# A change to a kernel

A Trainium2 kernel in raw Bass. Each change is traced through the code before it is run; then its result is given, and at the end why.

## The inputs

From the reference program:

~~~python
kernel_name = 'mk_decoder_preln_d1_seqx_r4_ae3bd0'
~~~

The reference program's inputs, by name, type and shape:

~~~text
x: float32 [8, 256, 256]
ctx_1024: float32 [8, 77, 256]
mask_BxSxS2_bk1: bool [8, 256, 77]
L0_attn_W_q: float32 [256, 256]
L0_attn_W_k: float32 [256, 256]
L0_attn_W_v: float32 [256, 256]
L0_attn_W_o: float32 [256, 256]
L0_xattn_W_Q: float32 [256, 1024]
L0_xattn_W_K: float32 [256, 1024]
L0_xattn_W_V: float32 [256, 1024]
L0_xattn_W_O: float32 [1024, 256]
L0_ffn_W_fc: float32 [1024, 256]
L0_ffn_b_fc: float32 [1024]
L0_ffn_A_fc: float32 [16, 256]
L0_ffn_B_fc: float32 [1024, 16]
L0_ffn_W_proj: float32 [256, 1024]
L0_ffn_b_proj: float32 [256]
L0_ffn_A_proj: float32 [16, 1024]
L0_ffn_B_proj: float32 [256, 16]
~~~

## The kernel

This version passes the check below. Parts that the changes do not touch are left out, as marked.

~~~python
from contextlib import ExitStack
import numpy as np
import concourse.bass as bass
from concourse import mybir
P = 128
F32 = mybir.dt.float32
F32R = mybir.dt.float32r
BF16 = mybir.dt.bfloat16
U8 = mybir.dt.uint8
ALU = mybir.AluOpType
ACT = mybir.ActivationFunctionType
AX_X = mybir.AxisListType.X
RMAX = bass.bass_isa.ReduceOp.max
EPS = 1e-5
QMAX = 127.0
ROUND = 12582912.0
NEG = -float(2.0 ** 100)
LORA_SCALE = 2.0
def decoder_layer(nc, x, ctxT, mask, wqT, wkT, wvT, woT, wQT, wK, wV, wO, wfcT, bfc, Afc, BfcT,
                  wpjT, bpj, Apj, BpjT, cos, sin, out):
    NB, T, D = x.shape
    QT = T // P
    KD = D // P
    H = 16
    DH = D // H
    HH = H // 2
    HI = DH // 2
    S2 = mask.shape[2]
    XD = wK.shape[1]
    XM = XD // P
    DX = XD // H
    R = Afc.shape[1]
    F = wfcT.shape[1]
    FM = F // P
    PAIR = 2 * S2
    QUAD = 4 * S2
    ROWS2 = H * S2
    W = 256
    STK = 3 * DH
    SX = 64
    SQ = SX - 2
    SCALE = float(DH) ** -0.5
    XSCALE = float(DX) ** -0.5
    with ExitStack() as ctx:
        def sb(name, shape, dt=F32):
            return ctx.enter_context(nc.sbuf_tensor(name, shape, dt))
        def sem(name):
            return ctx.enter_context(nc.semaphore(name))
        bank = ctx.enter_context(nc.psum_tensor("banks", [P, 8, 512], F32))
        def halves(b, w=W):
            return bank[:, b, :].rearrange("p (a n) -> p a n", n=w)
        ident = sb("ident", [P, P])
        ident_bf = sb("ident_bf", [P, P], BF16)
        causal_qk = sb("causal_qk", [P, 2, P], BF16)
        cos_t = sb("cos_t", [P, T])
# ... lines 56 to 58 left out
        def pair(name, shape):
            return sb(name + "_hi", shape, F32R), sb(name + "_lo", shape, F32R)
        low_shapes = {"wqkv": [P, KD, 3 * D], "wo": [P, KD, D], "wo2": [P, XM, D],
                      "wfc": [P, KD, F], "wpj": [P, FM, D], "hid": [P, FM, T], "ck": [P, KD, ROWS2]}
        with ExitStack() as before:
            raws, raws_hi = ({name: before.enter_context(nc.sbuf_tensor(name + part, [P, int(np.prod(shape[1:]))], F32))
# ... lines 65 to 80 left out
        rc_a = sb("rc_a", [P, QT, H])
        q_stack = sb("q_stack", [P, HH, T], F32R)
        k_stack = sb("k_stack", [P, HH, T], F32R)
        v_aug = sb("v_aug", [P, QT, H, 32])
        probs = sb("probs", [P, 8, 3 * P])
        tcos = probs[:, 0:4, :].rearrange("p a b -> p (a b)")[:, 0:2 * T].rearrange("p (j t) -> p j t", j=2)
        tsin = probs[:, 4:8, :].rearrange("p a b -> p (a b)")[:, 0:2 * T].rearrange("p (j t) -> p j t", j=2)
        mneg = sb("mneg", [P, 2, 2, HH])
        mneg_s = sb("mneg_s", [P, QT, 2, 2, HH], F32R)
        mnegT = sb("mnegT", [32, T], F32R)
        x1 = [sb(f"x1_{r}", [P, QT, D]) for r in range(2)]
# ... lines 92 to 103 left out
        LOAD = KD * XD
        with ExitStack() as before:
            kT_place = before.enter_context(nc.sbuf_tensor("kT", [P, 4 * NB * S2], F32R))
# ... lines 107 to 115 left out
        NS = NB * S2
        HS = NS // 2
        VT = -(-NS // P)
# ... lines 119 to 124 left out
        FS = len(fold_slots)
        FOLDS = XM * KD
# ... lines 127 to 135 left out
        ck_dram = nc.dram_tensor("ck_dram", [P, KD, XM, NB, PAIR], F32, kind="Internal").ap()
        rot_dram = nc.dram_tensor("rot_dram", [2, 2, 2, P, T], F32, kind="Internal").ap()
        v2_dram = nc.dram_tensor("v2_dram", [NS, XD], F32, kind="Internal").ap()
        block = ctx.enter_context(nc.Block())
        trig_ld, const_ld, const_ok = sem("trig_ld"), sem("const_ld"), sem("const_ok")
        q_zero, v2_zero, rows_zero = sem("q_zero"), sem("v2_zero"), sem("rows_zero")
        weights = ("qkv", "ctx", "wk", "wv", "wo", "fc", "pj", "wo2", "wq")
# ... lines 143 to 159 left out
        rot_st, stack_ld, shift_ld = sem("rot_st"), [sem(f"stack_ld{half}") for half in range(2)], sem("shift_ld")
        s_ps, s_max = sem("s_ps"), sem("s_max")
        m_split, mT_ps, mT_ok = sem("m_split"), sem("mT_ps"), sem("mT_ok")
        st_ps, p_ok, pv_ps, causal_ok = sem("st_ps"), sem("p_ok"), sem("pv_ps"), sem("causal_ok")
# ... lines 164 to 177 left out
        def shifted_banks(a, g):
            ring = (0,) if a < 3 else (0, 5)
            return len(ring), ring[g % len(ring)]
        def last_element(b):
            return b == NB - 1
        def norm_index(b, n):
            return 2 * b + n if b < NB - 2 else 2 * (NB - 2) + 2 * n + b - (NB - 2)
        def turned_bank(b, n):
            return 7 if n else 0 if last_element(b) else 3
        def scores2_bank(b):
            return 1 if last_element(b) else 3
        def output2_bank(b):
            return 0 if last_element(b) else 7
        def hidden_bank(b, g):
            return 3 + g % 2 if b == NB - 2 else 3 + g
        def normed(b):
            return xaT if last_element(b) else xbT
        def cross_weights(b):
            return probs[:].rearrange("p h n -> p (h n)")[:, 0:4 * T].rearrange("p (h t) -> p h t", t=T) \
                if last_element(b) else p2T
        def elements(first, step, drain):
            def run(eng):
                first()
                for b in range(1, NB - 2):
                    step(b + 2, b, b + 3 if b < NB - 3 else None, b + 4 if b < NB - 4 else None)
                drain()
            return run
        STACK_DMAS = 8
# ... lines 206 to 212 left out
        def folded(i, half):
            return fold_slots[i % FS][:, half * NS:(half + 1) * NS].rearrange("p (b a s) -> p b a s", a=2, s=S2)
# ... lines 215 to 217 left out
        def raw_half(b, k, h):
            if not last_element(b):
                return ck_raw[:, k, 2 * h * QUAD:2 * (h + 1) * QUAD]
            place = rot_f[k][:, 0:2 * QUAD] if h else stacks_f[k][:, ROWS2:ROWS2 + 2 * QUAD]
            return place.bitcast(F32)
        def ck_low(b, k, g):
            at = slice(g % 2 * QUAD, (g % 2 + 1) * QUAD)
            if last_element(b):
                return (rot_f[k][:, 0:2 * QUAD] if g > 1 else stacks_f[k][:, ROWS2:ROWS2 + 2 * QUAD])[:, at]
            return ck[1][:, k, g * QUAD:(g + 1) * QUAD]
        def ck_high(b, k, g):
            return (stacks_f[k] if last_element(b) else ck[0][:, k])[:, g * QUAD:(g + 1) * QUAD]
        RAW_DMAS = [3, 1, 1, 1, 1, 1, 1, 1, 1]
        def load_raw(eng, k, *views):
            for dst, src in views:
                eng.dma_start(dst, src).then_inc(w_ld[k], 16)
        def tiles(k, n):
            return raw_of[k].rearrange("p (k n) -> p k n", n=n)
        def rows(w):
            return w.rearrange("(k p) n -> p k n", p=P)
        @block.sync
        def _(sp):
            def first_input():
                sp.dma_start(x_in[:], x[0].rearrange("(q p) d -> p q d", p=P)).then_inc(x_ld, 16)
# ... lines 242 to 254 left out
            def trig_tables():
                sp.dma_start(cos_t[:], cos).then_inc(trig_ld, 16)
                sp.dma_start(sin_t[:], sin).then_inc(trig_ld, 16)
            def biases():
                sp.dma_start(bfc_t[:], bfc).then_inc(const_ld, 16)
                sp.dma_start(bpj_t[:], bpj.broadcast_to([P, D])).then_inc(const_ld, 16)
            def lora_columns():
                sp.dma_start(up_raw[:], Afc.rearrange("(k p) r -> p k r", p=P)).then_inc(lora_ld, 16)
                sp.wait_ge(rows_zero, 1)
                sp.dma_start(x2[0:R, 1, :], BpjT).then_inc(lora_ld, 16)
            def store_folded(m, k):
                i = KD * m + k
                sp.wait_ge(fold_ok[k], 2 * m + 2)
                sp.dma_start(ck_dram[:, k, m].rearrange("p b n -> p (b n)"), fold_slots[i % FS]).then_inc(fold_st[i % FS], 16)
            def load_x(n):
                sp.wait_ge(xn_a_ok, n)
                sp.sem_inc(waited_sp, 1)
                sp.dma_start(x_in[:], x[n].rearrange("(q p) d -> p q d", p=P)).then_inc(x_ld, 16)
            def store_rotated(n):
                for half in range(2):
                    sp.wait_ge(stack_ld[half], 16 * STACK_DMAS * n)
                    sp.sem_inc(waited_sp, 1)
                for w in range(2):
                    for piece, done in ((0, rot_hi), (1, rot_lo)):
                        sp.wait_ge(done, 2 * n + w + 1)
                        sp.sem_inc(waited_sp, 1)
                        sp.dma_start(rot_dram[w, piece].rearrange("j x t -> x j t"),
                                     rot_s[piece][:, w].bitcast(F32)).then_inc(rot_st, 16)
            def stacks(n, half):
# ... lines 284 to 288 left out
                if not (n == 0):
                    sp.wait_ge(st_ps, HH * (n - 1) + HH // 2 * (half + 1))
                    sp.sem_inc(waited_sp, 1)
                part = slice(half * HH // 2, (half + 1) * HH // 2)
                for w, (stack, pieces, one) in enumerate(((q_stack, 0, 2 * DH), (k_stack, DH, 0))):
                    rows = rot_dram[w].rearrange("c j (i g p) t -> p (c j i) g t", g=HH, p=2)
                    for p in range(2):
                        at = 64 * p + pieces
                        sp.dma_start(stack[at:at + 2 * DH, part, :].bitcast(F32),
                                     rows[p, :, part]).then_inc(stack_ld[half], 16)
                        at = 64 * p + one
                        sp.dma_start(stack[at:at + DH, part, :].bitcast(F32),
                                     rows[p, 0:DH, part]).then_inc(stack_ld[half], 16)
            def residual_input(a):
                if a >= 2:
                    sp.wait_ge(x2_ok, a - 1)
                    sp.sem_inc(waited_sp, 1)
                sp.dma_start(x1[a % 2][:], x[a].rearrange("(q p) d -> p q d", p=P)).then_inc(xres_ld[a % 2], 16)
            def shifts(a):
                sp.wait_ge(mT_ok, a + 1)
                sp.sem_inc(waited_sp, 1)
                for p in range(2):
                    sp.dma_start(q_stack[64 * p + SQ:64 * p + SX, :, :].bitcast(F32),
                                 mnegT[p * H:(p + 1) * H, :].bitcast(F32)).then_inc(shift_ld, 16)
            def context(b):
# ... lines 314 to 319 left out
                if last_element(b):
                    sp.wait_ge(st_ps, HH * NB)
                    sp.sem_inc(waited_sp, 1)
                    sp.wait_ge(rot_st, 16 * 4 * NB)
# ... lines 324 to 331 left out
            def context_values(b):
                if b == 0:
                    sp.wait_ge(v2_zero, 1)
                sp.wait_ge(c2_ps, 4 * b)
                sp.sem_inc(waited_sp, 1)
                sp.dma_start(v2w[0:S2], v2_dram.rearrange("(b s) n -> b s n", s=S2)[b]).then_inc(v2_ld, 16)
# ... lines 338 to 393 left out
            def step(a, b, n, m):
                A, N, M = (e is not None for e in (a, n, m))
# ... lines 396 to 409 left out
            def drain():
                context(7)
                context_values(7)
            elements(first, step, drain)(sp)
        @block.gpsimd
        def _(pool):
            pool.memset(ident[:], 0.0)
            pool.memset(causal_qk[:], 0.0).then_inc(const_ok, 1)
            pool.wait_ge(const_ok, 1)
            pool.affine_select(out=ident[:], in_=ident[:], compare_op=ALU.not_equal, fill=1.0, base=0,
                               pattern=[[-1, P]], channel_multiplier=1).then_inc(const_ok, 1)
            pool.affine_select(out=causal_qk[:, 1, :], in_=causal_qk[:, 1, :], compare_op=ALU.is_ge, fill=NEG, base=0,
                               pattern=[[-1, P]], channel_multiplier=1).then_inc(const_ok, 1)
            pool.wait_ge(const_ok, 2)
            pool.tensor_copy(ident_bf[:], ident[:]).then_inc(const_ok, 1)
            pool.memset(x2[:, 1, :], 0.0).then_inc(rows_zero, 1)
            pool.memset(half_a[:], -0.5)
            pool.memset(v_aug[:], 0.0).then_inc(const_ok, 1)
            pool.wait_ge(const_ok, 5)
            pool.memset(v_aug[:, :, :, DH:DH + 1], 1.0).then_inc(const_ok, 1)
            pool.memset(k_stack[:].bitcast(F32), 1.0).then_inc(const_ok, 1)
            def lora_rows():
                pool.memset(up_a[:].bitcast(F32), 0.0).then_inc(up_zero, 1)
                pool.memset(raws_hi["wpj"][:], 0.0).then_inc(up_zero, 1)
                pool.wait_ge(up_zero, 2)
                pool.dma_start(lora_a[0:R, :], Apj).then_inc(lora_rows_ld, 16)
                for group in range(4):
                    pool.dma_start(lora_b[32 * group:32 * group + R, :], BfcT).then_inc(lora_rows_ld, 16)
            def store_values(t):
                rows_t = min(P, NS - t * P)
                pool.wait_ge(vx_ok, 2 * t + 2)
                pool.dma_start(v2_dram[t * P:t * P + rows_t, :], v_stage[t][0:rows_t]).then_inc(vx_st, 16)
            def split_lo(k):
                pool.wait_ge(w_hi[k], 1)
                pool.tensor_tensor(split_to[k][1], raw_of[k], split_to[k][0].bitcast(F32),
                                   ALU.subtract).then_inc(w_lo[k], 1)
            def context_keys(b, g):
                pool.wait_ge(ck_hi, 4 * b + g + 1)
                for k in range(KD):
                    raw = raw_half(b, k, g // 2)[:, g % 2 * QUAD:(g % 2 + 1) * QUAD]
                    last = pool.tensor_tensor(ck_low(b, k, g), raw, ck_high(b, k, g).bitcast(F32), ALU.subtract)
                last.then_inc(ck_lo, 1)
            def rotate(a, w):
                pool.wait_ge(trig, 2 * a + w + 1)
                if w == 0 and not (a < 2):
                    pool.wait_ge(ut_ps, a - 1)
                pool.tensor_tensor(rot[:, w, 0, :], tcos[:, 0, :], tsin[:, 1, :], ALU.subtract)
                pool.tensor_tensor(rot[:, w, 1, :], tcos[:, 1, :], tsin[:, 0, :], ALU.add).then_inc(rot_ok, 1)
                pool.wait_ge(rot_hi, 2 * a + w + 1)
                pool.wait_ge(rot_ok, 2 * a + w + 1)
                if w == 0 and not (a == 0):
                    pool.wait_ge(rot_st, 16 * 4 * a)
                pool.tensor_tensor(rot_s[1][:, w], rot[:, w], rot_s[0][:, w].bitcast(F32),
                                   ALU.subtract).then_inc(rot_lo, 1)
            def inverse_deviation(rs, ve_ok, rs_ok, n):
                pool.wait_ge(ve_ok, n + 1)
                pool.tensor_tensor(rs[:], rs[:], half_a[:], ALU.pow).then_inc(rs_ok, 1)
            def normalise(b, g):
                pool.wait_ge(rc2_ok, 4 * b + g + 1)
                pool.tensor_tensor(sc2[g % 2], sc2[g % 2],
                                   rc2[:, g % 2].rearrange("p q a -> p q a ()").broadcast_to([P, QT, 4, S2]),
                                   ALU.mult).then_inc(nrm_ok, 1)
            def causal(a, g):
                pool.wait_ge(p_ok, HH * a + g + 1)
                pool.sem_inc(waited_pool, 1)
                n = 2 * g % 8
                for h in (n, n + 1):
                    diagonal = probs[:, h, 0:2 * P].rearrange("p (c n) -> p c n", n=P)
                    last = pool.affine_select(out=diagonal, in_=diagonal, compare_op=ALU.is_ge, fill=0.0, base=0,
                                              pattern=[[0, 2], [1, P]], channel_multiplier=-1)
                last.then_inc(causal_ok, 1)
            def residual_bias(b):
                if b == 0:
                    pool.wait_ge(const_ld, 16 * 2)
                pool.wait_ge(x2_ok, b + 1)
                pool.wait_ge(y_ok, b)
                for q in range(QT):
                    last = pool.tensor_tensor(x2b[:, q, :], x2[:, q, :], bpj_t[:], ALU.add)
                last.then_inc(x2b_ok, 1)
            def store_result(b):
                pool.wait_ge(y_ok, b + 1)
                pool.dma_start(out[b].rearrange("(q p) d -> p q d", p=P), y).then_inc(y_st, 16)
# ... lines 492 to 557 left out
            def step(a, b, n, m):
                A, N, M = (e is not None for e in (a, n, m))
# ... lines 560 to 604 left out
                store_result(6)
                residual_bias(7)
                store_result(7)
            elements(first, step, drain)(pool)
            pool.wait_ge(y_st, 16 * NB)
        @block.tensor
        def _(pe):
            def product(dst, w, x_, first, last, **kw):
                pe.matmul(dst, w[0], x_[0], start=first, stop=False, **kw)
                pe.matmul(dst, w[0], x_[1], start=False, stop=False, **kw)
                return pe.matmul(dst, w[1], x_[0], start=False, stop=last, **kw)
            def both(pr, *index):
                return [v[index] for v in pr]
            def keys(m):
                if m == 0:
                    pe.wait_ge(w_lo[CTX_W], 1)
                    pe.wait_ge(w_lo[WK_W], 1)
                else:
                    pe.wait_ge(fold_ok[0], 2 * m - 1)
                at = 3 + 2 * ((5 * m - 2) % 2) if m else 3
                for half in range(2):
                    for k in range(KD):
                        mm = product(bank[:, at + half, 0:HS], both(wk2, slice(None), k, slice(m * P, m * P + P)),
                                     both(ctx_s, slice(None), k, slice(half * HS, (half + 1) * HS)),
                                     k == 0, k == KD - 1)
                mm.then_inc(kx_ps, 1)
            def fold(m, k):
                if m == 0 and k == 0:
                    pe.wait_ge(w_lo[WQ_W], 1)
                if k == 0:
                    pe.wait_ge(kx_hi, m + 1)
                    pe.wait_ge(kx_lo, m + 1)
                for half in range(2):
                    if k == 0:
                        if m > 0:
                            pe.wait_ge(fold_ok[1], 2 * m - 1 + half)
                        at = 3 + 2 * ((5 * m + 1 + half) % 2)
                    else:
                        if half == 0:
                            pe.wait_ge(fold_ok[0], 2 * m + 2)
                        elif m + 1 < XM:
                            pe.wait_ge(kx_hi, m + 2)
                            pe.wait_ge(kx_lo, m + 2)
                        at = 3 + 2 * ((5 * m + 4 + half) % 2)
                    for first_, last_, i, j in ((True, False, 0, 0), (False, False, 0, 1), (False, True, 1, 0)):
                        for p in range(2):
                            rows = slice(64 * p, 64 * p + DX)
                            mm = pe.matmul(bank[:, at + p, 0:HS], wq2[i][rows, m, k * P:(k + 1) * P],
                                           kT[m % 2][j][rows, half * HS:(half + 1) * HS], start=first_, stop=last_,
                                           skip_group_check=True)
                    mm.then_inc(fold_ps, 1)
            def values2(t):
                if t == 0:
                    pe.wait_ge(w_lo[WV_W], 1)
                    for k in range(KD):
                        pe.wait_ge(fold_ok[k], 2 * XM)
                rows = min(P, NS - t * P)
                for half in range(2):
                    n = 2 * t + half
                    if n >= 4:
                        pe.wait_ge(vx_ok, n - 3)
                    for k in range(KD):
                        mm = product(bank[0:rows, 3 + n % 4, :], both(ctx_s, slice(None), k, slice(t * P, t * P + rows)),
                                     both(wfc, slice(None), k, slice(half * 512, (half + 1) * 512)),
                                     k == 0, k == KD - 1)
                    mm.then_inc(vx_ps, 1)
            def gather_largest(n):
                pe.wait_ge(wmax_ok[n], 1)
                if n == 0:
                    pe.wait_ge(lora_add, 4)
                pe.transpose(bank[0:32, 7, 0:P], wmax[:, n, 0:1].broadcast_to([P, 32]), ident[:]).then_inc(wmax_ps[n], 1)
            def spread_largest(n):
                pe.wait_ge(wmax_ok[n], 2)
                pe.transpose(bank[:, 7, 0:32], wmax[0:32, n, 1:2].broadcast_to([32, P]), ident[0:32, 0:32]).then_inc(wmax_ps[n], 1)
            def lora_down(c):
                if c == 0:
                    pe.wait_ge(wstep[1], 1)
                    pe.wait_ge(lora_ld, 16 * 2)
                    pe.wait_ge(lora_rows_ld, 16 * 5)
                else:
                    pe.wait_ge(lora_add, c)
                for j in range(2):
                    m = 2 * c + j
                    mm = pe.matmul(bank[:, 7, j * D:(j + 1) * D], lora_a[:, m * P:(m + 1) * P], x2[:, 1, :],
                                   start=True, stop=True)
                mm.then_inc(down_ps, 1)
            def transpose_a(a):
                if a == 0:
                    pe.wait_ge(const_ok, 7)
                pe.wait_ge(xn_a_ok, a + 1)
                if a == 1:
                    pe.wait_ge(trig, 2)
                if not (a < 2):
                    pe.wait_ge(att_ok, a - 1)
                for k in range(KD):
                    for q in range(QT):
                        mm = pe.transpose(bank[:, 1, k * T + q * P:k * T + (q + 1) * P],
                                          xn_a[:, q, k * P:(k + 1) * P], ident[:])
                mm.then_inc(xaT_ps, 1)
            def project(a, w):
                if w == 0:
                    pe.wait_ge(xaT_hi, a + 1)
                    pe.wait_ge(xaT_lo, a + 1)
                    if a == 0:
                        pe.wait_ge(w_lo[QKV_W], 1)
                    else:
                        pe.wait_ge(v_ok, a)
                for j in range(2):
                    for k in range(KD):
                        mm = product(halves(2 - w)[:, j, :],
                                     both(wqkv, slice(None), k, slice(w * D + j * P, w * D + (j + 1) * P)),
                                     both(xaT, slice(None), k), k == 0, k == KD - 1)
                mm.then_inc(qk_ps, 1)
            def project_v(a):
                pe.wait_ge(trig, 2 * a + 1)
                for q in range(QT):
                    for k in range(KD):
                        mm = product(halves(2)[:, q, :], both(xaT, slice(None), k, slice(q * P, (q + 1) * P)),
                                     both(wqkv, slice(None), k, slice(2 * D, 3 * D)), k == 0, k == KD - 1)
                mm.then_inc(v_ps, 1)
            def scores(a, g, rotated):
                if g == 0:
                    pe.wait_ge(stack_ld[0], 16 * STACK_DMAS * (a + 1))
                    pe.wait_ge(trig, 2 * rotated)
                    if a > 0:
                        pe.wait_ge(x1_ok, a)
                elif g == 1:
                    pe.wait_ge(v_ok, a + 1)
                    pe.wait_ge(s_max, H * a + 1)
                else:
                    if g == HH // 2:
                        pe.wait_ge(stack_ld[1], 16 * STACK_DMAS * (a + 1))
                    pe.wait_ge(s_max, H * a + 2 * g - 1)
                banks = ((2 * g) % 3, (2 * g + 1) % 3)
                for q in (1, 0):
                    for p in range(2):
                        rows = slice(64 * p, 64 * p + SQ)
                        keys_q = (q + 1) * P
                        mm = pe.matmul(halves(banks[p])[:, 1 - q, 0:keys_q], q_stack[rows, g, q * P:(q + 1) * P],
                                       k_stack[rows, g, 0:keys_q], start=(q == 1), stop=(q == 0), skip_group_check=True)
                mm.then_inc(s_ps, 1)
            def transpose_max(a):
                pe.wait_ge(m_split, 2 * a + 2)
                for q in range(QT):
                    mm = pe.transpose(bank[0:32, 0, q * P:(q + 1) * P],
                                      mneg_s[:, 1 - q].rearrange("p a c h -> p (a c h)").bitcast(F32), ident[:])
                mm.then_inc(mT_ps, 1)
            def shifted(a, g):
                if g == 0:
                    pe.wait_ge(shift_ld, 16 * 2 * (a + 1))
                ring, bk = shifted_banks(a, g)
                if g >= ring:
                    pe.wait_ge(p_ok, HH * a + g + 1 - ring)
                for k in (1, 0):
                    for p in range(2):
                        rows = slice(64 * p, 64 * p + SX)
                        mm = pe.matmul(halves(bk + p)[:, 1 - k, k * P:T], k_stack[rows, g, k * P:(k + 1) * P],
                                       q_stack[rows, g, k * P:T], start=(k == 1), stop=(k == 0), skip_group_check=True)
                mm.then_inc(st_ps, 1)
            def weigh(a, g):
                pe.wait_ge(causal_ok, HH * a + 2 * g + 2)
                if g == 0:
                    pe.wait_ge(v_ok, a + 1)
                if g == 2:
                    pe.wait_ge(u_ok, 2 * a + 1)
                dst = halves(2)[:, g % 2, :]
                for j in range(4):
                    pe.matmul(dst[32 * j:32 * j + 32, :], v_aug[:, 0, 4 * g + j, :],
                              probs[:, (4 * g + j) % 8, P:3 * P], start=True, stop=False, skip_group_check=True)
                for j in range(4):
                    mm = pe.matmul(dst[32 * j:32 * j + 32, P:T], v_aug[:, 1, 4 * g + j, :],
                                   probs[:, (4 * g + j) % 8, 0:P], start=False, stop=True, skip_group_check=True)
                mm.then_inc(pv_ps, 1)
            def turn_a(a):
                pe.wait_ge(u_ok, 2 * a + 2)
                for q in range(QT):
                    for g in range(4):
                        mm = pe.transpose(bank[:, q, g * P:(g + 1) * P], unnorm[:, g, q * P:(q + 1) * P], ident[:])
                mm.then_inc(ut_ps, 1)
            def turn_back_a(a):
                pe.wait_ge(att_ok, a + 1)
                for k in range(KD):
                    for q in range(QT):
                        mm = pe.transpose(bank[:, 0, k * T + q * P:k * T + (q + 1) * P],
                                          attn[:, q, k * P:(k + 1) * P], ident[:])
                mm.then_inc(atT_ps, 1)
            def output_a(a):
                pe.wait_ge(att_hi, a + 1)
                pe.wait_ge(att_lo, a + 1)
                if a == 0:
                    pe.wait_ge(w_lo[WO_W], 1)
                for q in range(QT):
                    for k in range(KD):
                        mm = product(halves(0)[:, q, :], both(attn_s, slice(None), k, slice(q * P, (q + 1) * P)),
                                     both(wo, slice(None), k), k == 0, k == KD - 1)
                mm.then_inc(o_ps, 1)
            def transpose_b(b, n):
                pe.wait_ge(xn_b_ok, norm_index(b, n) + 1)
                if n == 0 and b == 0:
                    pe.wait_ge(vx_ok, 2 * VT)
                elif n == 0 and not last_element(b):
                    pe.wait_ge(gl_ok, 4 * b - 3)
                elif n == 1 and last_element(b):
                    pe.wait_ge(y_ok, b)
                for k in range(KD):
                    for q in range(QT):
                        mm = pe.transpose(bank[:, turned_bank(b, n), k * T + q * P:k * T + (q + 1) * P],
                                          xn_b[:, q, k * P:(k + 1) * P], ident[:])
                mm.then_inc(xbT_ps, 1)
            def scores2(b, g):
                pe.wait_ge(ck_hi, 4 * b + g + 1)
                pe.wait_ge(ck_lo, 4 * b + g + 1)
                if g == 0:
                    pe.wait_ge(xbT_hi, norm_index(b, 0) + 1)
                    pe.wait_ge(xbT_lo, norm_index(b, 0) + 1)
                    pe.wait_ge(mask_ok, b + 1)
                    if not last_element(b):
                        pe.wait_ge(gl_ok, 4 * b)
                else:
                    pe.wait_ge(sub_ok, 4 * b + g)
                at = scores2_bank(b)
                for q in range(QT):
                    pe.matmul(bank[:, at + q, 0:QUAD], ident_bf[:], mask_bf[:, q].rearrange("p a s -> p (a s)"),
                              start=True, stop=False)
                for q in range(QT):
                    for k in range(KD):
                        mm = product(bank[:, at + q, 0:QUAD], both(normed(b), slice(None), k, slice(q * P, (q + 1) * P)),
                                     (ck_high(b, k, g), ck_low(b, k, g)), False, k == KD - 1)
                mm.then_inc(s2_ps, 1)
            def transpose2(b, g):
                pe.wait_ge(nrm_ok, 4 * b + g + 1)
                if g > 0 or last_element(b):
                    pe.wait_ge(c2_lo, 4 * b + g)
                for c in range(2):
                    for p in range(2):
                        for q in range(QT):
                            at = (q * 4 + 2 * c + p) * S2
                            width = min(P, 8 * S2 - at)
                            mm = pe.transpose(bank[0:width, 5 + c, p * T + q * P:p * T + (q + 1) * P],
                                              sc2[g % 2].rearrange("p q a s -> p (q a s)")[:, at:at + width], ident[:])
                mm.then_inc(t2_ps, 1)
            def weigh2(b, g):
                pe.wait_ge(p2T_ok, 4 * b + g + 1)
                if g == 0:
                    pe.wait_ge(v2_ld, 16 * (b + 1))
                for c in range(2):
                    for j in range(4):
                        col = (2 * g + c) * P + 32 * j
                        mm = pe.matmul(halves(5)[32 * j:32 * j + 32, c, :], v2w[:, col:col + 32],
                                       cross_weights(b)[:, 2 * c + j // 2, :], start=True, stop=True, skip_group_check=True)
                mm.then_inc(c2_ps, 1)
            def output2(b, g):
                if g == 0:
                    if not last_element(b):
                        pe.wait_ge(y_ok, b)
                    if b == 0:
                        pe.wait_ge(w_lo[WO2_W], 1)
                        pe.wait_ge(wstep[0], 1)
                pe.wait_ge(c2_hi, 4 * b + g + 1)
                pe.wait_ge(c2_lo, 4 * b + g + 1)
                for c in range(2):
                    m = 2 * g + c
                    for q in range(QT):
                        mm = product(halves(output2_bank(b))[:, q, :], both(c2, slice(None), c, slice(q * P, (q + 1) * P)),
                                     both(wo2, slice(None), m), m == 0 and q == 0, m == XM - 1,
                                     skip_group_check=True)
                mm.then_inc(o2_ps, 1)
            def narrow(b):
                pe.wait_ge(xbT_hi, norm_index(b, 1) + 1)
                pe.wait_ge(xbT_lo, norm_index(b, 1) + 1)
                if b == 0:
                    pe.wait_ge(up_a_ok, 2)
                for k in range(KD):
                    for piece in range(2):
                        mm = pe.matmul(bank[:, 7, 0:T], up_a[:, k, :], normed(b)[piece][:, k, :],
                                       start=(k == 0 and piece == 0), stop=(k == KD - 1 and piece == 1))
                mm.then_inc(up_ps, 1)
            def hidden(b, g):
                if g == 0:
# ... lines 884 to 886 left out
                    elif last_element(b):
                        pe.wait_ge(gl_ok, 4 * b)
                elif g >= 2 and b == NB - 2:
                    pe.wait_ge(gl_ok, 4 * b + g - 1)
                for c in range(2):
                    m = 2 * g + c
                    for k in range(KD):
                        for piece in range(2):
                            pe.matmul(halves(hidden_bank(b, g))[:, c, :], wfc[0][:, k, m * P:(m + 1) * P], normed(b)[piece][:, k, :],
                                      start=(c == 0 and k == 0 and piece == 0), stop=False, skip_group_check=True)
                if g == 0:
                    pe.wait_ge(up_lo, b + 1)
                    if b == 0:
                        pe.wait_ge(up_b_ok, 3)
                for c in range(2):
                    m = 2 * g + c
                    mm = pe.matmul(halves(hidden_bank(b, g))[:, c, :], up_b[:, m * P:(m + 1) * P], up_x[:], start=False, stop=True,
                                   skip_group_check=True)
                mm.then_inc(fc_ps, 1)
            def project_down(b, g):
                pe.wait_ge(hid_lo, 4 * b + g + 1)
                if g == 0 and b == 0:
                    pe.wait_ge(w_lo[PJ_W], 1)
                for c in range(2):
                    m = 2 * g + c
                    for q in range(QT):
                        mm = product(halves(7)[:, q, :], both(hid, slice(None), m, slice(q * P, (q + 1) * P)),
                                     both(wpj, slice(None), m), m == 0 and q == 0, m == FM - 1,
                                     skip_group_check=True)
                if g == 3:
                    mm.then_inc(y_ps, 1)
# ... lines 918 to 1071 left out
            def step(a, b, n, m):
                A, N, M = (e is not None for e in (a, n, m))
# ... lines 1074 to 1207 left out
        def _(act):
            def split_hi(k):
                if k == PJ_W:
                    act.wait_ge(lora_add, 4)
                    act.wait_ge(up_b_ok, 3)
                else:
                    act.wait_ge(w_ld[k], 16 * RAW_DMAS[k])
                act.activation(split_to[k][0], raw_of[k], ACT.Copy).then_inc(w_hi[k], 1)
            def keys(m):
                act.wait_ge(kx_ps, m + 1)
                if m > 1:
                    act.wait_ge(fold_ps, 4 * (m - 1))
                at = 3 + 2 * ((5 * m - 2) % 2) if m else 3
                copy(kT[m % 2][0].rearrange("p (h n) -> p h n", h=2), bank[:, at:at + 2, 0:HS], kx_hi)
            def fold(m, half):
                i = KD * m
                act.wait_ge(fold_ps, 4 * m + half + 1)
                if half == 0 and i >= FS:
                    act.wait_ge(fold_st[i % FS], 16 * (i // FS))
                at = 3 + 2 * ((5 * m + 1 + half) % 2)
                copy(folded(i, half), bank[:, at:at + 2, 0:HS].rearrange("p a (b s) -> p b a s", s=S2), fold_ok[0])
            def values2(t):
                rows = min(P, NS - t * P)
                if t == 0:
                    act.wait_ge(fold_st[2], 16 * len(range(2, FOLDS, FS)))
                for half in range(2):
                    n = 2 * t + half
                    act.wait_ge(vx_ps, n + 1)
                    act.activation(v_stage[t][0:rows, half * 512:(half + 1) * 512], bank[0:rows, 3 + n % 4, :],
                                   ACT.Copy).then_inc(vx_ok, 1)
            def copy(dst, src, done):
                act.activation(dst, src, ACT.Copy).then_inc(done, 1)
            def xaT_part(a):
                act.wait_ge(xaT_ps, a + 1)
                act.wait_ge(v_ps, a)
                copy(xaT[0][:].rearrange("p k t -> p (k t)"), bank[:, 1, :], xaT_hi)
            def values(a):
                act.wait_ge(v_ps, a + 1)
                act.wait_ge(pv_ps, 4 * a)
                copy(v_aug[:, :, :, 0:DH], halves(2).rearrange("p q (h d) -> p q h d", h=H), v_ok)
            def rotated(a, w):
                act.wait_ge(rot_ok, 2 * a + w + 1)
                if w == 0 and not (a == 0):
                    act.wait_ge(rot_st, 16 * 4 * a)
                copy(rot_s[0][:, w], rot[:, w], rot_hi)
            def maxima(a):
                act.wait_ge(mT_ps, a + 1)
                act.wait_ge(shift_ld, 32 * a)
                copy(mnegT[:], bank[0:32, 0, 0:T], mT_ok)
            def exponentials(a, g, rotated):
                act.wait_ge(st_ps, HH * a + g + 1)
                if g < 4:
                    if g == 0:
                        act.wait_ge(pv_ps, 4 * a)
                        act.wait_ge(rot_ok, 2 * rotated)
                else:
                    act.wait_ge(pv_ps, 4 * a + g // 2 - 1)
                bk = shifted_banks(a, g)[1]
                n = 2 * g % 8
                act.activation(probs[:, n:n + 2, :], bank[:, bk:bk + 2, P:4 * P], ACT.Exp,
                               scale=SCALE).then_inc(p_ok, 1)
            def unnormalised(a, c, rotated):
                act.wait_ge(pv_ps, 4 * a + 2 * c + 2)
                if c == 0:
                    act.wait_ge(rot_lo, 2 * rotated)
                copy(unnorm[:, 2 * c:2 * c + 2], halves(2), u_ok)
            def attention_hi(a):
                act.wait_ge(atT_ps, a + 1)
                copy(attn_s[0].rearrange("p k t -> p (k t)"), bank[:, 0, :], att_hi)
            def xbT_part(b, n):
                act.wait_ge(xbT_ps, norm_index(b, n) + 1)
                if n == 0 and last_element(b):
                    act.wait_ge(v_ps, NB)
                else:
                    act.wait_ge(fc_ps if n == 0 else s2_ps, 4 * b + 4 * n)
                copy(normed(b)[0][:].rearrange("p k t -> p (k t)"), bank[:, turned_bank(b, n), :], xbT_hi)
            def context_keys(b, g):
                act.wait_ge(ck_ld[g // 2], 16 * KD * (b + 1))
                if g == 0 and b == 0:
                    act.wait_ge(vx_ps, 2 * VT)
                for k in range(KD):
                    raw = raw_half(b, k, g // 2)[:, g % 2 * QUAD:(g % 2 + 1) * QUAD]
                    last = act.activation(ck_high(b, k, g), raw, ACT.Copy)
                last.then_inc(ck_hi, 1)
            def exponentials2(b, g):
                act.wait_ge(sub_ok, 4 * b + g + 1)
                act.activation(sc2[g % 2], sc2[g % 2], ACT.Exp, scale=XSCALE).then_inc(e2_ok, 1)
            def probabilities2(b, g):
                act.wait_ge(t2_ps, 4 * b + g + 1)
                if g == 0 and last_element(b):
                    act.wait_ge(pv_ps, 4 * NB)
                elif g == 0:
                    act.wait_ge(hid_lo, 4 * b)
                else:
                    act.wait_ge(c2_ps, 4 * b + g)
                copy(cross_weights(b).rearrange("p (c a) t -> p c (a t)", c=2), bank[:, 5:7, :], p2T_ok)
            def context_hi(b, g):
                act.wait_ge(c2_ps, 4 * b + g + 1)
                act.wait_ge(o2_ps, 4 * b + g)
                copy(c2[0][:], halves(5), c2_hi)
            def narrow(b):
                act.wait_ge(up_ps, b + 1)
                act.wait_ge(fc_ps, 4 * b)
                copy(up_x[:], bank[:, 7, 0:T], up_hi)
            def hidden(b, g):
                act.wait_ge(fc_ps, 4 * b + g + 1)
                if g == 0:
# ... lines 1315 to 1317 left out
                    act.wait_ge(y_ps, b)
                if g < 2 and last_element(b):
                    act.wait_ge(hid_lo, 4 * b + g - 1)
                if g >= 2:
# ... lines 1322 to 1447 left out
            def step(a, b, n, m):
                A, N, M = (e is not None for e in (a, n, m))
# ... lines 1450 to 1545 left out
        def _(dve):
            def split_lo(k):
                dve.wait_ge(w_hi[k], 1)
                dve.tensor_tensor(split_to[k][1], raw_of[k], split_to[k][0].bitcast(F32),
                                  ALU.subtract).then_inc(w_lo[k], 1)
            def largest(n, k):
                dve.wait_ge(w_ld[k], 16)
                dve.tensor_reduce(wmax[:, n, 0:1], raw_of[k], AX_X, ALU.max,
                                  apply_absolute_value=True).then_inc(wmax_ok[n], 1)
            def largest_of_all(n):
                dve.wait_ge(wmax_ps[n], 1)
                dve.tensor_reduce(wmax[0:32, n, 1:2], bank[0:32, 7, 0:P], AX_X, ALU.max).then_inc(wmax_ok[n], 1)
            def scale(n, k):
                dve.wait_ge(wmax_ps[n], 2)
                dve.tensor_scalar(wscale[:, n:n + 1], bank[:, 7, 0:1], 1.0 / QMAX, None, ALU.mult).then_inc(wstep[n], 1)
                dve.wait_ge(wstep[n], 1)
                dve.reciprocal(winv[:, n:n + 1], wscale[:, n:n + 1]).then_inc(wstep[n], 1)
            def quantise(n, k, part):
                w = raw_of[k]
                dve.wait_ge(wstep[n], 2 + part)
                if part == 0:
                    dve.tensor_scalar(w, w, winv[:, n:n + 1], ROUND, ALU.mult, ALU.add).then_inc(wstep[n], 1)
                elif part == 1:
                    dve.tensor_scalar(w, w, ROUND, QMAX, ALU.subtract, ALU.min).then_inc(wstep[n], 1)
                elif k == FC_W:
                    dve.tensor_scalar(split_to[k][0], w, -QMAX - 1.0, None, ALU.max).then_inc(wstep[n], 1)
                else:
                    dve.tensor_scalar(w, w, -QMAX - 1.0, wscale[:, n:n + 1], ALU.max, ALU.mult).then_inc(wstep[n], 1)
            def up_weights():
                dve.wait_ge(up_zero, 1)
                dve.wait_ge(lora_ld, 16 * 2)
                for group in range(4):
                    last = dve.tensor_copy(up_a[:, :, 32 * group:32 * group + R], up_raw[:])
                last.then_inc(up_a_ok, 1)
                dve.wait_ge(up_a_ok, 1)
                low(up_a[:, :, 96:96 + R], up_raw[:], up_a[:, :, 96:96 + R], up_a_ok)
            def up_rows():
                dve.wait_ge(wstep[0], 5)
                dve.wait_ge(lora_rows_ld, 16 * 5)
                dve.tensor_scalar(lora_b, lora_b, winv[:, 0:1], LORA_SCALE, ALU.mult, ALU.mult).then_inc(up_b_ok, 1)
                dve.wait_ge(up_b_ok, 1)
                dve.tensor_copy(up_b, lora_b).then_inc(up_b_ok, 1)
                dve.wait_ge(up_b_ok, 2)
                low(up_b[64:96, :], lora_b[64:96, :], up_b[64:96, :], up_b_ok)
            def narrow_lo(b):
                dve.wait_ge(up_hi, b + 1)
                low(up_x[32:64, :], bank[32:64, 7, 0:T], up_x[32:64, :], up_lo)
            def add_lora(n, k, c):
                w = raw_of[k][:, c * 512:(c + 1) * 512]
                dve.wait_ge(wstep[n], 5)
                dve.wait_ge(down_ps, c + 1)
                dve.scalar_tensor_tensor(out=w, in0=bank[:, 7, :], scalar=LORA_SCALE, in1=w,
                                         op0=ALU.mult, op1=ALU.add).then_inc(lora_add, 1)
            def clear_queries():
                dve.memset(q_stack[:].bitcast(F32), 0.0).then_inc(q_zero, 1)
            def clear_values():
                dve.wait_ge(vx_st, 16 * VT)
                dve.memset(v2w[64:P, :], 0.0).then_inc(v2_zero, 1)
            def keys(m):
                dve.wait_ge(kx_hi, m + 1)
                at = 3 + 2 * ((5 * m - 2) % 2) if m else 3
                low(kT[m % 2][1].rearrange("p (h n) -> p h n", h=2), bank[:, at:at + 2, 0:HS],
                    kT[m % 2][0].rearrange("p (h n) -> p h n", h=2), kx_lo)
            def fold(m, half):
                i = KD * m + 1
                dve.wait_ge(fold_ps, 4 * m + half + 3)
                if half == 0 and i >= FS:
                    dve.wait_ge(fold_st[i % FS], 16 * (i // FS))
                at = 3 + 2 * ((5 * m + 4 + half) % 2)
                dve.tensor_copy(folded(i, half), bank[:, at:at + 2, 0:HS].rearrange("p a (b s) -> p b a s", s=S2)) \
                    .then_inc(fold_ok[1], 1)
            def statistics(src, st, mv, rs, sems, ve_ok, n):
                st_ok, mv_ok, rs_ok, xn_ok = sems
                for q in range(QT):
                    last = dve.bn_stats(st[:, q, :], src[:, q, :])
                last.then_inc(st_ok, 1)
                dve.wait_ge(st_ok, n + 1)
                dve.sem_inc(waited_dve, 1)
                for q in range(QT):
                    last = dve.bn_aggr(mv[:, q, :], st[:, q, :])
                last.then_inc(mv_ok, 1)
                dve.wait_ge(mv_ok, n + 1)
                dve.tensor_scalar(rs[:], mv[:, :, 1:2], EPS, None, ALU.add).then_inc(ve_ok, 1)
            def norm(src, xn, mv, rs, sems, n):
                st_ok, mv_ok, rs_ok, xn_ok = sems
                dve.wait_ge(rs_ok, n + 1)
                for q in range(QT):
                    last = dve.tensor_scalar(xn[:, q, :], src[:, q, :], mv[:, q, 0:1], rs[:, q, :],
                                             ALU.subtract, ALU.mult)
                last.then_inc(xn_ok, 1)
            def low(dst, src, hi, done):
                dve.tensor_tensor(dst, src, hi.bitcast(F32), ALU.subtract).then_inc(done, 1)
            sems_a = (lna_st, lna_mv, lna_rs, xn_a_ok)
            sems_b = (lnb_st, lnb_mv, lnb_rs, xn_b_ok)
            def statistics_a(a):
                dve.wait_ge(x_ld, 16 * (a + 1))
                statistics(x_in, st_a, mv_a, rs_a, sems_a, lna_ve, a)
            def norm_a(a):
                dve.wait_ge(xaT_ps, a)
                norm(x_in, xn_a, mv_a, rs_a, sems_a, a)
            def xaT_part(a):
                dve.wait_ge(xaT_hi, a + 1)
                low(xaT[1][:].rearrange("p k t -> p (k t)"), bank[:, 1, :],
                    xaT[0][:].rearrange("p k t -> p (k t)"), xaT_lo)
# ... lines 1650 to 1664 left out
            def maxima(a, h):
                if h == 0:
                    dve.wait_ge(m_split, 2 * a)
                    if a == 0:
                        dve.wait_ge(const_ok, 3)
                if h % 2 == 0:
                    dve.wait_ge(s_ps, HH * a + h // 2 + 1)
                    dve.sem_inc(waited_dve, 1)
                for q in (1, 0):
                    keys_q = (q + 1) * P
                    scores_q = bank[:, h % 3, (1 - q) * 2 * P:(1 - q) * 2 * P + keys_q]
                    last = dve.tensor_tensor_reduce(
                        out=scores_q, in0=scores_q, in1=causal_qk[:, 1 - q:2].rearrange("p a n -> p (a n)"),
                        scale=-1.0, scalar=-NEG, op0=ALU.add, op1=ALU.min,
                        accum_out=mneg[:, 1 - q, h % 2, h // 2:h // 2 + 1])
                last.then_inc(s_max, 1)
            def split_max(a):
                dve.wait_ge(s_max, H * a + H)
                dve.wait_ge(mT_ps, a)
                dve.tensor_copy(mneg_s[:, :, :, 0, :], mneg[:]).then_inc(m_split, 1)
                dve.wait_ge(m_split, 2 * a + 1)
                low(mneg_s[:, :, :, 1, :], mneg[:], mneg_s[:, :, :, 0, :], m_split)
            def attention(a):
                dve.wait_ge(ut_ps, a + 1)
                u = bank[:, 0:QT, :].rearrange("p q (h e) -> p q h e", h=H)
                dve.reciprocal(rc_a[:], u[:, :, :, DH]).then_inc(rca_ok, 1)
                dve.wait_ge(rca_ok, a + 1)
                for q in range(QT):
                    last = dve.tensor_tensor(attn[:, q, :].rearrange("p (h d) -> p h d", h=H), u[:, q, :, 0:DH],
                                             rc_a[:, q].rearrange("p h -> p h ()").broadcast_to([P, H, DH]), ALU.mult)
                last.then_inc(att_ok, 1)
            def attention_lo(a):
                dve.wait_ge(att_hi, a + 1)
                low(attn_s[1].rearrange("p k t -> p (k t)"), bank[:, 0, :],
                    attn_s[0].rearrange("p k t -> p (k t)"), att_lo)
            def residual_a(a):
                dve.wait_ge(o_ps, a + 1)
                dve.wait_ge(xres_ld[a % 2], 16 * (a // 2 + 1))
                dve.tensor_tensor(x1[a % 2][:], halves(0), x1[a % 2][:], ALU.add).then_inc(x1_ok, 1)
            def mask_bias(b):
                dve.wait_ge(mask_ld, 16 * (b + 1))
                dve.wait_ge(s2_ps, 4 * b)
                for q in range(QT):
                    last = dve.tensor_scalar(mask_bf[:, q], mask_u8[:, q:q + 1, :].broadcast_to([P, 4, S2]),
                                             NEG, None, ALU.mult)
                last.then_inc(mask_ok, 1)
            def statistics_b(b, n):
                dve.wait_ge(x1_ok if n == 0 else x2_ok, b + 1)
                statistics(x1[b % 2] if n == 0 else x2, st_b, mv_b, rs_b, sems_b, lnb_ve, norm_index(b, n))
            def norm_b(b, n):
                dve.wait_ge(xbT_ps, norm_index(b, n))
                if n == 0 and b == 0:
                    dve.wait_ge(vx_st, 16 * VT)
                norm(x1[b % 2] if n == 0 else x2, xn_b, mv_b, rs_b, sems_b, norm_index(b, n))
            def xbT_part(b, n):
                dve.wait_ge(xbT_hi, norm_index(b, n) + 1)
                low(normed(b)[1][:].rearrange("p k t -> p (k t)"), bank[:, turned_bank(b, n), :],
                    normed(b)[0][:].rearrange("p k t -> p (k t)"), xbT_lo)
            def softmax2(b, g):
                r = g % 2
                at = scores2_bank(b)
                dve.wait_ge(s2_ps, 4 * b + g + 1)
                ps = bank[:, at:at + QT, 0:QUAD].rearrange("p q (a s) -> p q a s", s=S2)
                dve.tensor_reduce(mx2[:, r], ps, AX_X, ALU.max).then_inc(mx2_ok, 1)
                dve.wait_ge(mx2_ok, 4 * b + g + 1)
# ... lines 1730 to 1735 left out
            def sums2(b, g):
                r = g % 2
                dve.wait_ge(e2_ok, 4 * b + g + 1)
                dve.tensor_reduce(sm2[:, r], sc2[r], AX_X, ALU.add).then_inc(sm2_ok, 1)
                dve.wait_ge(sm2_ok, 4 * b + g + 1)
                dve.reciprocal(rc2[:, r], sm2[:, r]).then_inc(rc2_ok, 1)
            def context_lo(b, g):
                dve.wait_ge(c2_hi, 4 * b + g + 1)
                low(c2[1][:], halves(5), c2[0][:], c2_lo)
            def residual_b(b):
                dve.wait_ge(o2_ps, 4 * b + 4)
                dve.wait_ge(x2b_ok, b)
                dve.tensor_tensor(x2[:], halves(output2_bank(b)), x1[b % 2][:], ALU.add).then_inc(x2_ok, 1)
            def hidden_lo(b, g):
                dve.wait_ge(hid_hi, 4 * b + g + 1)
                low(hid[1][:, 2 * g:2 * g + 2], gl[:, g % 2], hid[0][:, 2 * g:2 * g + 2], hid_lo)
            def result(b):
                dve.wait_ge(y_ps, b + 1)
                dve.wait_ge(x2b_ok, b + 1)
                dve.wait_ge(y_st, 16 * b)
                dve.tensor_tensor(y, halves(7), x2b, ALU.add).then_inc(y_ok, 1)
# ... lines 1757 to 1915 left out
            def step(a, b, n, m):
                A, N, M = (e is not None for e in (a, n, m))
# ... lines 1918 to 2036 left out
IN_ORDER = ["x", "ctxT", "mask", "wqT", "wkT", "wvT", "woT", "wQT", "wK", "wV", "wO", "wfcT", "bfc", "Afc", "BfcT",
            "wpjT", "bpj", "Apj", "BpjT", "cos", "sin"]
def rotary_tables(tokens, head_width, repeat):
    half = head_width // 2
    theta = np.float32(10000.0) ** (np.float32(-2.0) * np.arange(half, dtype=np.float32) / np.float32(head_width))
    angles = np.arange(tokens, dtype=np.float32)[None, :] * theta.astype(np.float32)[:, None]
    rows = [np.repeat(f(angles).astype(np.float32), repeat, axis=0) for f in (np.cos, np.sin)]
    return rows
def kernel(x, ctx_1024, mask_BxSxS2_bk1, L0_attn_W_q, L0_attn_W_k, L0_attn_W_v, L0_attn_W_o, L0_xattn_W_Q,
# ... lines 2046 to 2049 left out
    H = 16
    nb, tokens, d = x.shape
    hw = d // H
    def rotary_order(w):
        w = np.asarray(w).reshape(H // 2, 2, hw // 2, 2, d)
        return w.transpose(4, 3, 2, 0, 1).reshape(d, d)
# ... lines 2056 to 2067 left out
    }
    nc = bacc.Bacc("TRN2", target_bir_lowering=False, num_devices=1)
    arrays, args = {}, []
    for name in IN_ORDER:
        a = np.ascontiguousarray(laid[name])
        arrays[f"in_{name}"] = a
        args.append(nc.dram_tensor(f"in_{name}", a.shape, mybir.dt.from_np(a.dtype), kind="ExternalInput").ap())
    out = nc.dram_tensor("out_y", x.shape, F32, kind="ExternalOutput").ap()
# ... lines 2076 to 2079 left out
~~~

## The check

Each version is built for the chip and then run in the instruction-level simulator with its race detector on. The run must end, and the outputs must be finite and agree with the reference within bounds. A version can fail by a data race, a semaphore race, a deadlock, NaN or inf, wrong values, a read of memory that it has not written, or a refusal by the build. The simulator fills memory that was never written with NaN and refuses most reads of bytes that still belong to an earlier tile. The race detector takes semaphore waits and drains, with what follows from them, as order. Queue order serves between TensorE's matmuls and transposes, except in the row-tile case below; on another engine it does not order a compute instruction's write after an earlier compute instruction's read, whatever the distance. It also counts as data races, when nothing orders them, two engines on one PSUM bank and 32-partition quadrant, reads included; two matmuls from different row tiles of one tiling mode into one bank and quadrant; and two Pool instructions in which different Q7 cores both read or both write the same 16 partitions, the cores being counted from each operand's start partition. A wait on an engine's compute instruction covers its earlier compute instructions. Most reads of SBUF or PSUM bytes last written under another tensor's name are refused, padding included.

## Change 1, to the kernel above

~~~diff
--- before.py
+++ after.py
@@ -722,6 +722,11 @@
                         mm = product(halves(2)[:, q, :], both(xaT, slice(None), k, slice(q * P, (q + 1) * P)),
                                      both(wqkv, slice(None), k, slice(2 * D, 3 * D)), k == 0, k == KD - 1)
                 mm.then_inc(v_ps, 1)
+            def keep_busy(at, n):
+                pe.wait_ge(const_ok, 7)
+                for _ in range(n):
+                    pe.matmul(bank[:, at, 3 * P:4 * P], ident_bf[:], ident_bf[:], start=False, stop=False,
+                              skip_group_check=True)
             def scores(a, g, rotated):
                 if g == 0:
                     pe.wait_ge(stack_ld[0], 16 * STACK_DMAS * (a + 1))
@@ -743,7 +748,10 @@
                         mm = pe.matmul(halves(banks[p])[:, 1 - q, 0:keys_q], q_stack[rows, g, q * P:(q + 1) * P],
                                        k_stack[rows, g, 0:keys_q], start=(q == 1), stop=(q == 0), skip_group_check=True)
                 mm.then_inc(s_ps, 1)
+                if a in (1, 2) and g < HH - 1:
+                    keep_busy(banks[1], 6)
             def transpose_max(a):
+                keep_busy((H - 1) % 3, 12)
                 pe.wait_ge(m_split, 2 * a + 2)
                 for q in range(QT):
                     mm = pe.transpose(bank[0:32, 0, q * P:(q + 1) * P],
~~~

### Trace

1. The diff, hunk by hunk.
- Hunk 1 adds `keep_busy(at, n)` on TensorE: a wait `const_ok >= 7`, then n matmuls of `ident_bf` by `ident_bf` into `bank[:, at, 384:512]`, all 128 partitions, `start=False`, no increment.
- Hunk 2 calls `keep_busy(banks[1], 6)` after the `s_ps` increment in `scores`, for a in (1, 2) and g from 0 to 6.
- Hunk 3 calls `keep_busy(0, 12)` at the head of `transpose_max`, since (16 - 1) % 3 = 0, ahead of `pe.wait_ge(m_split, 2 * a + 2)`.

2. Operands and the new wait. `ident_bf` is bf16 in SBUF, written by `pool.tensor_copy(ident_bf[:], ident[:]).then_inc(const_ok, 1)`. The Pool increments number 1 (memset), 2 and 3 (selects), 4 (copy), 5, 6 and 7. The value 7 is the final total, so it is reached and includes the copy. The output is 128 fp32 columns inside one bank, which is legal for TensorE. No deadlock or unwritten operand arises here.

3. Do the dummy writes spoil data? In `scores`, q = 1 writes `halves(...)[:, 0, 0:256]`, columns 0 to 255, and q = 0 writes `[:, 1, 0:128]`, columns 256 to 383. `maxima` on VectorE touches `0:256` and `256:384`. Columns 384 to 511 are disjoint from both, and `start=False` clears no written-bits. The score values stay intact.

4. Banks per trip in hunk 2. `banks[1] = (2g + 1) % 3` gives 1, 0, 2, 1, 0, 2, 1 for g = 0 to 6. Head h = 2g + 1 lives in bank `h % 3`, which is that same bank.

5. Does anything order the dummy matmuls against VectorE on that bank? Take a = 1, g = 0. The last score matmul does `mm.then_inc(s_ps, 1)`, taking `s_ps` to 9. The six dummy matmuls into bank 1 follow it and increment nothing. VectorE `maxima(1, 0)` waits `s_ps, HH * a + h // 2 + 1` = 9 and works on bank 0. `maxima(1, 1)` has an odd h, so `if h % 2 == 0` skips the wait. It then reads and writes `bank[:, 1, 0:256]` and `bank[:, 1, 256:384]` on all four quadrants. Its only cover from TensorE is `s_ps >= 9`, which covers the score matmul and its predecessors, not the later dummy matmuls.

6. The opposite direction. The dummy matmuls wait only on `const_ok`. The next TensorE wait on VectorE, `s_max, H * a + 1` in `scores(1, 1)`, is issued after them. Neither side is therefore ordered before the other. In time, `maxima(1, 0)` runs first and the short matmuls may well finish before `maxima(1, 1)` starts, but elapsed time is not a semaphore wait or a drain. The Trainium skill, in "PSUM — Partial Sum Buffer", states that two engines on one bank and quadrant collide even at different addresses, and that the guard must be a semaphore per bank and quadrant. The check counts this pair as a data race.

7. Middle and last trips. At a = 1, g = 3 the dummies go to bank 1; `maxima(1, 6)` waits `s_ps >= 12` and `maxima(1, 7)` uses bank 1 with no further wait. At g = 6 the bank is 13 % 3 = 1, with `maxima(1, 13)` behind `s_ps >= 15`. The same gap repeats on every trip and again for a = 2.

8. A cross-tile question. The score matmuls use rows 0 to 61 and 64 to 125, two row tiles, while the dummy uses 128 rows, a different tiling mode. The check's row-tile rule covers one mode only, so queue order serves between them.

9. Hunk 3, which runs already at a = 0. The twelve matmuls into bank 0 are issued before the wait on `m_split`. The last printed wait on `s_max` is in `scores(a, 7)`: `H * a + 13`, which covers heads 0 to 12. Head 15 lies in bank 0: `scores(a, 7)` has banks (2, 0), and `maxima(a, 15)` is covered only by `s_ps >= 8a + 8` from `maxima(a, 14)`. The dummies follow that increment. The wait that ordered bank 0 in the passing code, `m_split >= 2a + 2` behind `s_max, H * a + H`, now comes after these writes. On the printed lines TensorE and VectorE share bank 0 unordered.

10. The `first` and `step` bodies that place these calls are left out; any other wait between `scores(a, 7)` and `transpose_max(a)` cannot be seen. Hunk 2 does not depend on that, since its dummies sit directly after the increment within one function.

11. Forecast. The likely first report is the bank 0 conflict between `keep_busy(0, 12)` and `maxima(0, 15)`. If an unseen wait closed it, the bank 1 conflict at a = 1, g = 0 follows, with no printed line ordering it. Both are PSUM bank conflicts between TensorE and VectorE. Wrong values and deadlock are not indicated, so the version should fail by a data race.

Verdict before the run: it fails with a data race (chance of passing: 6 in 100).

### Result

The version failed with a data race.

~~~text
PsumBankConflict: PSUM bank conflict (core 0): DVE READ(banks) and the earlier PE WRITE(banks) both use PSUM bank 1, partitions 0-31, and nothing orders them: the earlier instruction is PE instruction #582 and engine DVE is only synchronized with PE instructions through #576.
Prior Instruction I-1960 :  PE Matmult out=[dt.float32@banks_set+896:[[4096, 128], [1, 128]]] in=[dt.bfloat16@ident_bf_set:[[128, 128], [1, 128]], dt.bfloat16@ident_bf_set:[[128, 128], [1, 128]]] start_tensor_calc=False stop_tensor_calc=False tile_size=(128, 128) tile_position=(0, 0) 
Current Instruction I-7307 : DVE TENSOR_TENSOR_REDUCE_ADD_MIN out=[dt.float32@banks_set+512:[[4096, 128], [1, 256]], dt.float32@mneg_set+8:[[32, 128], [1, 1]]] in=[dt.float32@banks_set+512:[[4096, 128], [1, 256]], dt.bfloat16@causal_qk_set:[[256, 128], [1, 256]], 1267650600228229400000000000000, -1] isa_opcode=174 verify=True op_name=TENSOR_TENSOR_REDUCE_ADD_MIN rd1_en=True subdim=0 shape=CustomDveShape.TTSS imm2=0.0 row=1 perf_max=0 stateful=False 
~~~

## Trying a fix

Step 5 found it: PE #582, the sixth dummy in bank 1, follows #576, the last PE instruction that DVE's `s_ps` wait covers. The last dummy must carry that increment, since all three score banks are busy. Step 9's bank 0 needs `s_max` awaited too.

~~~diff
--- before.py
+++ after.py
@@ -726,6 +726,7 @@
                 pe.wait_ge(const_ok, 7)
                 for _ in range(n):
-                    pe.matmul(bank[:, at, 3 * P:4 * P], ident_bf[:], ident_bf[:], start=False, stop=False,
-                              skip_group_check=True)
+                    mm = pe.matmul(bank[:, at, 3 * P:4 * P], ident_bf[:], ident_bf[:], start=False, stop=False,
+                                   skip_group_check=True)
+                return mm
             def scores(a, g, rotated):
                 if g == 0:
@@ -748,8 +749,9 @@
                         mm = pe.matmul(halves(banks[p])[:, 1 - q, 0:keys_q], q_stack[rows, g, q * P:(q + 1) * P],
                                        k_stack[rows, g, 0:keys_q], start=(q == 1), stop=(q == 0), skip_group_check=True)
+                if a in (1, 2) and g < HH - 1:
+                    mm = keep_busy(banks[1], 6)
                 mm.then_inc(s_ps, 1)
-                if a in (1, 2) and g < HH - 1:
-                    keep_busy(banks[1], 6)
             def transpose_max(a):
+                pe.wait_ge(s_max, H * a + H)
                 keep_busy((H - 1) % 3, 12)
                 pe.wait_ge(m_split, 2 * a + 2)
~~~

`s_ps` still rises once per trip, now after the dummies, so both heads' `maxima` follow them; the score matmuls' own waits already free the bank. The added `s_max` target is one that `split_max` awaits before `m_split`, so it brings no new deadlock, and it frees bank 0. Columns 384 to 511 stay clear of the scores. The remaining risk is a left-out user of these banks, which seems small. Chance of passing: 90 in 100.

The patched version passed the check.

The pass confirms that the moved `s_ps` increment orders the `scores` dummies; the patched version was not run on a chip. The patch cures the fault but gives up overlap: even heads, on another bank, now wait for the dummies as well. On the printed lines the filler in `transpose_max` also no longer fills the wait for the last heads. "Step 9's bank 0 needs `s_max` awaited too" is a guess at left-out lines: the failing run had passed `keep_busy(0, 12)` at a = 0 unreported, and that wait was not tested alone. "The last dummy must carry that increment" is too strong: dummies issued before the score matmuls, behind the same waits, would be covered by the increment where it stood.

## Why change 1 failed

The Trainium skill, "PSUM — Partial Sum Buffer", asks for a semaphore guard by bank and quadrant, not by address. Before the change the increment sat on each group's last matmul, and from g = 1 on the score matmuls waited on `s_max` for the bank's earlier head. By the skill, a chip raises `PSUM_COLLISION` and can read wrong data if the two accesses overlap in time (not run).

The trace in hindsight. Step 5 decided it, and step 6 is right that elapsed time is no order.

Step 11 ranked the faults wrongly with "likely first report is the bank 0 conflict"; the report is bank 1. `scores(1, 0)` waits on `x1_ok`, which follows `transpose_max(0)`, so `keep_busy(0, 12)` had already run at a = 0 without a report. A left-out wait likely ordered it there. For later values of a the question stays open: the failing run stopped first, and the patched version waits on all sixteen heads.

Step 9, and "The next TensorE wait" in step 6, rested on the left-out `first` and `step` bodies. Step 10's "Hunk 2 does not depend on that" claims too much: a left-out VectorE wait between two `maxima` calls could cover the added matmuls. The message excludes this for the reported pair only, so "on every trip" in step 7 stays unproved.

To carry over. When matmuls are added after an incrementing matmul, check whether another engine released by that increment uses the same PSUM bank and quadrant with no other wait ordering the two. The increment does not cover later matmuls, and disjoint columns give no protection.
